# A change to a kernel

A Trainium2 kernel in raw Bass. Each change is traced through the code before it is run; then its result is given, and at the end why.

## The inputs

From the reference program:

~~~python
kernel_name = 'mk_xattn_seq_d1_seqx_r2_9019f8'
~~~

The reference program's inputs, by name, type and shape:

~~~text
x: float32 [8, 1024, 1024]
ctx_2048: float32 [8, 64, 1024]
mask_BxS2_bf1: bool [8, 64]
L0_xattn_Wq: float32 [1024, 1024]
L0_xattn_Wk: float32 [1024, 1024]
L0_xattn_Wv: float32 [1024, 1024]
L0_xattn_Wo: float32 [1024, 1024]
L0_xattn_ln_gamma: float32 [1024]
L0_xattn_ln_beta: float32 [1024]
L0_xattn_gate: float32 [1]
~~~

## The kernel

This version passes the check below.

~~~python
from contextlib import ExitStack
import concourse.bass as bass
from concourse import mybir
ALU = mybir.AluOpType
ACT = mybir.ActivationFunctionType
AX = mybir.AxisListType
F32 = mybir.dt.float32
F32R = mybir.dt.float32r
U8 = mybir.dt.uint8
P = 128
EPS = 1e-5
HEAD = 64
def xattn_kernel(nc, x, x_t, ctx_x, mask, wq_t, wk_t, wv_t, wo_t, gamma, beta, gate, out):
    rows, D = x.shape
    B, S = mask.shape
    T = rows // B
    TB = 512
    NBLK = T // TB
    NC = D // P
    UNITS = NBLK * NC
    TILES = T // P
    TPB = TB // P
    CT = B * S // P
    G = NC // 2
    GROUPS = TPB * 2
    WSLOTS = 4
    SCORES_LAG, TRANSPOSE_LAG, VALUES_LAG, STORE_LAG = 1, 2, 3, 4
    assert NBLK == 2 and NC == 8 and CT == 4 and B * S == TB
    k_scr = nc.dram_tensor("k_scratch", [P, NC, B * S], F32, kind="Internal").ap()
    vhi_scr = nc.dram_tensor("v_hi_scratch", [B * S, D], F32, kind="Internal").ap()
    vlo_scr = nc.dram_tensor("v_lo_scratch", [B * S, D], F32, kind="Internal").ap()
    ot_scr = nc.dram_tensor("o_t_scratch", [B * D, T], F32, kind="Internal").ap()
    with ExitStack() as ctx:
        def sb(name, shape, dt=F32):
            return ctx.enter_context(nc.sbuf_tensor(name, shape, dt))
        def sem(name):
            return ctx.enter_context(nc.semaphore(name))
        def sems(name, n):
            return [sem(f"{name}{i}") for i in range(n)]
        banks = ctx.enter_context(nc.psum_tensor("banks", [P, 8, 512], F32))
        w_hi = sb("w_hi", [P, NC, D], F32R)
        w_lo = sb("w_lo", [P, NC, D], F32R)
        act_in = sb("act_in", [P, NC, TB])
        act_hi = sb("act_hi", [P, 2, NC, TB], F32R)
        act_lo = sb("act_lo", [P, 2, NC, TB], F32R)
        w_stage = sb("w_stage", [P, WSLOTS, D])
        k_diag = sb("k_diag", [P, NC, P])
        v_diag_hi = sb("v_diag_hi", [P, NC, P], F32R)
        v_diag_lo = sb("v_diag_lo", [P, NC, P], F32R)
        q_t = sb("q_t", [P, 2, TB])
        probs = sb("probs", [P, 4, TB])
        p_hi = sb("p_hi", [P, 2, TB], F32R)
        p_lo = sb("p_lo", [P, 2, TB], F32R)
        o_t = sb("o_t", [P, 2, TB])
        ident = sb("ident", [P, P])
        mask_u8 = sb("mask_u8", [P, B, S], U8)
        mask_bias = sb("mask_bias", [P, B, S])
        gamma_s = sb("gamma_s", [P, NC])
        beta_s = sb("beta_s", [P, NC])
        gate_s = sb("gate_s", [P, 1])
        tanh_gate = sb("tanh_gate", [P, 1])
        neg_half = sb("neg_half", [P, 1])
        stats = sb("stats", [P, CT, 2, 6])
        mean_var = sb("mean_var", [P, CT, 2])
        var_eps = sb("var_eps", [P, CT])
        rstd = sb("rstd", [P, CT])
        neg_max = sb("neg_max", [P, 2, GROUPS])
        row_sum = sb("row_sum", [P, 2, GROUPS])
        row_rec = sb("row_rec", [P, 2, GROUPS])
        ctx_n = act_in[:].rearrange("p c t -> p (c t)").rearrange("p (i d) -> p i d", i=CT)
        a_hi, a_lo = act_hi[:, 1], act_lo[:, 1]
        ring_hi = act_hi[:, 0].rearrange("p c t -> p (c t)").rearrange("p (s d) -> p s d", s=WSLOTS)
        ring_lo = act_lo[:, 0].rearrange("p c t -> p (c t)").rearrange("p (s d) -> p s d", s=WSLOTS)
        stage_slots = w_stage[:].rearrange("p s (h t) -> p (s h) t", h=2)
        v_out_hi = [stage_slots[:, i, :] for i in range(2 * CT)]
        v_out_lo = [probs[:, i, :] for i in range(4)] + [o_t[:, i, :] for i in range(2)] + \
                   [p_hi[:, i, :].bitcast(F32) for i in range(2)]
        res = [probs[:, 0:2, :], probs[:, 2:4, :], q_t[:, :, :], o_t[:, :, :]]
        consts_in = sem("consts_in")
        ident_zero = sem("ident_zero")
        ident_made = sem("ident_made")
        diag_zeroed = sem("diag_zeroed")
        mask_step = sem("mask_step")
        gate_ready = sem("gate_ready")
        ctx_in = sems("ctx_in", CT)
        stats_made = sem("stats_made")
        mean_made = sem("mean_made")
        var_added = sem("var_added")
        rstd_made = sem("rstd_made")
        normed = sem("normed")
        a_transposed = sem("a_transposed")
        a_scaled = sem("a_scaled")
        a_hi_made = sem("a_hi_made")
        a_lo_made = sem("a_lo_made")
        w_in = sems("w_in", WSLOTS)
        w_hi_made = sem("w_hi_made")
        kv_lo_made = sem("kv_lo_made")
        qo_lo_made = sem("qo_lo_made")
        k_done = sem("k_done")
        wv_used = sem("wv_used")
        k_copied = sem("k_copied")
        k_stored = sems("k_stored", 4)
        v_hi_copied = sem("v_hi_copied")
        v_lo_copied = sem("v_lo_copied")
        v_stored = sem("v_stored")
        k_in = sems("k_in", G)
        v_in = sems("v_in", G)
        act_loaded = sems("act_loaded", NC)
        act_hi_made = sem("act_hi_made")
        act_lo_made = sem("act_lo_made")
        q_done = sem("q_done")
        q_copied = sem("q_copied")
        scores_done = sem("scores_done")
        masked = sem("masked")
        max_done = sem("max_done")
        shifted = sem("shifted")
        exp_done = sem("exp_done")
        sum_done = sem("sum_done")
        rec_done = sem("rec_done")
        probs_done = sem("probs_done")
        p_transposed = sem("p_transposed")
        p_hi_made = sem("p_hi_made")
        p_lo_made = sem("p_lo_made")
        o_done = sem("o_done")
        o_copied = sem("o_copied")
        o_stored = sems("o_stored", 2)
        res_in = sems("res_in", 4)
        out_done = sem("out_done")
        out_added = sem("out_added")
        out_stored = sems("out_stored", 4)
        def wait(eng, s, value):
            if not isinstance(value, int) or value > 0:
                eng.wait_ge(s, value)
        def steps(b, lags):
            for j in range(UNITS):
                for stage, lag in lags:
                    ju = j - lag
                    if ju >= 0:
                        stage(b, ju)
                    elif not isinstance(b, int) or b > 0:
                        stage(b - 1, ju + UNITS)
        def last_steps(lags):
            for j in range(max(lag for _, lag in lags)):
                for stage, lag in lags:
                    if j < lag:
                        stage(B - 1, j - lag + UNITS)
        def all_batches(eng, lags):
            steps(0, lags)
            with eng.Fori(1, B - 1) as b:
                steps(b, lags)
            steps(B - 1, lags)
            last_steps(lags)
        def weight_chunk(w):
            c = w % NC
            return (wk_t, wv_t, wq_t, wo_t)[w // NC][c * P:(c + 1) * P, :]
        def split_target(w):
            if NC <= w < 2 * NC:
                return ring_hi[:, w % WSLOTS, :], ring_lo[:, w % WSLOTS, :]
            return w_hi[:, w % NC, :], w_lo[:, w % NC, :]
        block = ctx.enter_context(nc.Block())
        @block.sync
        def _(sp):
            def load_weight(w):
                if w - WSLOTS >= 2 * NC:
                    sp.wait_ge(qo_lo_made, w - WSLOTS - 2 * NC + 1)
                else:
                    wait(sp, kv_lo_made, w - WSLOTS + 1)
                sp.dma_start(w_stage[:, w % WSLOTS, :], weight_chunk(w)).then_inc(w_in[w % WSLOTS], 16)
            def load_act(b, blk, c, src):
                sp.dma_start(act_in[:, c, :], src[bass.ds(b * D + c * P, P), blk * TB:(blk + 1) * TB]
                             ).then_inc(act_loaded[c], 16)
            def load_k(b, q):
                for h in range(2):
                    r = slice(h * HEAD, (h + 1) * HEAD)
                    sp.dma_start(k_diag[r, 2 * q:2 * q + 2, r],
                                 k_scr[r, 2 * q:2 * q + 2, bass.ds(b * S, S)]).then_inc(k_in[q], 16)
            def load_v(b, q):
                for h in range(2):
                    r = slice(h * HEAD, (h + 1) * HEAD)
                    for diag, scr in ((v_diag_hi, vhi_scr), (v_diag_lo, vlo_scr)):
                        src = scr[bass.ds(b * S, S), 2 * q * P:(2 * q + 2) * P].rearrange(
                            "s (g e) -> s g e", g=2)[:, :, r]
                        sp.dma_start(diag[r, 2 * q:2 * q + 2, r].bitcast(F32), src).then_inc(v_in[q], 16)
            for i in range(CT):
                sp.dma_start(ctx_n[:, i, :], ctx_x[i * P:(i + 1) * P, :]).then_inc(ctx_in[i], 16)
            sp.dma_start(gamma_s[:], gamma).then_inc(consts_in, 16)
            sp.dma_start(beta_s[:], beta).then_inc(consts_in, 16)
            sp.dma_start(gate_s[:], gate.partition_broadcast(P)).then_inc(consts_in, 16)
            sp.dma_start(mask_u8[:], mask.partition_broadcast(P)).then_inc(consts_in, 16)
            for w in range(13):
                load_weight(w)
            for p in range(NC):
                sp.wait_ge(k_copied, p + 1)
                sp.dma_start(k_scr[:, p, :], probs[:, p % 4, :]).then_inc(k_stored[p % 4], 16)
            sp.wait_ge(a_transposed, NC)
            for c in range(NC):
                load_act(0, 0, c, x_t)
            for w in range(13, 24):
                load_weight(w)
            for s in k_stored:
                sp.wait_ge(s, 32)
            sp.wait_ge(diag_zeroed, 3)
            for q in range(G):
                load_k(0, q)
            for c in range(NC):
                sp.wait_ge(act_lo_made, c + 1)
                load_act(0, 1, c, x_t)
            for i in range(2 * CT):
                sp.wait_ge(v_lo_copied, i + 1)
                r, cols = slice(i // 2 * P, (i // 2 + 1) * P), slice(i % 2 * 512, (i % 2 + 1) * 512)
                sp.dma_start(vhi_scr[r, cols], v_out_hi[i]).then_inc(v_stored, 16)
                sp.dma_start(vlo_scr[r, cols], v_out_lo[i]).then_inc(v_stored, 16)
            sp.wait_ge(v_stored, 64 * CT)
            for q in range(G):
                load_v(0, q)
            for w in range(24, 24 + WSLOTS):
                load_weight(w)
            def store_o(b, j):
                u = b * UNITS + j
                sp.wait_ge(o_copied, u + 1)
                sp.dma_start(ot_scr[bass.ds(b * D + j % NC * P, P), j // NC * TB:(j // NC + 1) * TB],
                             o_t[:, j % 2, :]).then_inc(o_stored[j % 2], 16)
            def load_next_kv(b, j):
                if j < NC or j % 2 == 0 or (isinstance(b, int) and b == B - 1):
                    return
                sp.wait_ge(o_done, b * UNITS + j + 1)
                load_k(b + 1, (j - NC) // 2)
                load_v(b + 1, (j - NC) // 2)
            def load_block_after_next(b, j):
                blk, c = j // NC, j % NC
                sp.wait_ge(act_lo_made, (b * NBLK + blk + 1) * NC + c + 1)
                if isinstance(b, int) and b == B - 1:
                    sp.wait_ge(o_stored[c % 2], 16 * ((blk * NC + c) // 2 + 1))
                    load_act(0, blk, c, ot_scr)
                else:
                    load_act(b + 1, blk, c, x_t)
            all_batches(sp, [(load_block_after_next, 0), (store_o, STORE_LAG), (load_next_kv, STORE_LAG)])
            for w in range(24 + WSLOTS, 32):
                load_weight(w)
            for s in o_stored:
                sp.wait_ge(s, 16 * B * UNITS // 2)
            def load_res(b, j):
                v = b * TILES + j
                if isinstance(b, int) and b == 0 and j < 4:
                    sp.wait_ge(p_transposed, B * UNITS)
                else:
                    sp.wait_ge(out_stored[j % 4], 16 * (b * (TILES // 4) + j // 4))
                sp.dma_start(res[j % 4], x[bass.ds(v * P, P), :].rearrange("p (a n) -> p a n", a=2)
                             ).then_inc(res_in[j % 4], 16)
            def load_out_block(b, j):
                blk = j // TPB
                if isinstance(b, int) and b == B - 1:
                    return
                for c in (2 * (j % TPB), 2 * (j % TPB) + 1):
                    sp.wait_ge(act_lo_made, ((B + b) * NBLK + blk + 1) * NC + c + 1)
                    load_act(b + 1, blk, c, ot_scr)
            def store_out(b, j):
                v = b * TILES + j
                sp.wait_ge(out_added, v + 1)
                sp.dma_start(out[bass.ds(v * P, P), :].rearrange("p (a n) -> p a n", a=2), res[j % 4]
                             ).then_inc(out_stored[j % 4], 16)
            def out_batch(b):
                last = isinstance(b, int) and b == B - 1
                for j in range(TILES):
                    if j + 2 < TILES:
                        load_res(b, j + 2)
                    elif not last:
                        load_res(b + 1, j + 2 - TILES)
                    load_out_block(b, j)
                    store_out(b, j)
            load_res(0, 0)
            load_res(0, 1)
            out_batch(0)
            with sp.Fori(1, B - 1) as b:
                out_batch(b)
            out_batch(B - 1)
            for s in out_stored:
                sp.wait_ge(s, 16 * B * TILES // 4)
        @block.gpsimd
        def _(pool):
            nc.gpsimd.memset(ident[:], 0.0).then_inc(ident_zero, 1)
            pool.wait_ge(ident_zero, 1)
            nc.gpsimd.affine_select(out=ident[:], in_=ident[:], compare_op=ALU.not_equal, fill=1.0, base=0,
                                    pattern=[[-1, P]], channel_multiplier=1).then_inc(ident_made, 1)
            nc.gpsimd.memset(neg_half[:], -0.5).then_inc(ident_zero, 1)
            pool.wait_ge(ident_zero, 2)
            for i in range(CT):
                pool.wait_ge(var_added, i + 1)
                nc.gpsimd.tensor_tensor(rstd[:, i:i + 1], var_eps[:, i:i + 1], neg_half[:], ALU.pow
                                        ).then_inc(rstd_made, 1)
            for w in range(2 * NC):
                if w == NC:
                    nc.gpsimd.memset(k_diag[:], 0.0).then_inc(diag_zeroed, 1)
                    nc.gpsimd.memset(v_diag_hi[:].bitcast(F32), 0.0).then_inc(diag_zeroed, 1)
                    nc.gpsimd.memset(v_diag_lo[:].bitcast(F32), 0.0).then_inc(diag_zeroed, 1)
                hi, lo = split_target(w)
                pool.wait_ge(w_hi_made, w + 1)
                nc.gpsimd.tensor_tensor(lo, w_stage[:, w % WSLOTS, :], hi.bitcast(F32), ALU.subtract
                                        ).then_inc(kv_lo_made, 1)
            def split_lo(n, par, c):
                pool.wait_ge(act_hi_made, n * NC + c + 1)
                nc.gpsimd.tensor_tensor(act_lo[:, par, c, :], act_in[:, c, :], act_hi[:, par, c, :].bitcast(F32),
                                        ALU.subtract).then_inc(act_lo_made, 1)
            for c in range(NC):
                split_lo(0, 0, c)
            def normalise(b, j):
                u = b * UNITS + j
                pr = probs[:, j % 4, :].rearrange("p (g s) -> p g s", s=S)
                rec = row_rec[:, j % 2, :].unsqueeze(2).to_broadcast([P, GROUPS, S])
                pool.wait_ge(rec_done, u + 1)
                nc.gpsimd.tensor_tensor(pr, pr, rec, ALU.mult).then_inc(probs_done, 1)
            def split_next(b, j):
                split_lo(b * NBLK + j // NC + 1, (j // NC + 1) % 2, j % NC)
            all_batches(pool, [(split_next, 0), (normalise, TRANSPOSE_LAG)])
            def out_batch(b):
                for j in range(TILES):
                    blk = j // TPB
                    if isinstance(b, int) and b == B - 1 and blk == 1:
                        continue
                    for c in (2 * (j % TPB), 2 * (j % TPB) + 1):
                        split_lo((B + b) * NBLK + blk + 1, (blk + 1) % 2, c)
            with pool.Fori(0, B - 1) as b:
                out_batch(b)
            out_batch(B - 1)
        @block.scalar
        def _(act):
            def split_weight_hi(w):
                act.wait_ge(w_in[w % WSLOTS], 16 * (w // WSLOTS + 1))
                if NC + WSLOTS <= w < 2 * NC:
                    act.wait_ge(wv_used, w - NC - WSLOTS + 1)
                elif w == 2 * NC:
                    act.wait_ge(k_done, 2)
                nc.scalar.copy(split_target(w)[0], w_stage[:, w % WSLOTS, :]).then_inc(w_hi_made, 1)
            def split_hi(n, par, c):
                nc.scalar.copy(act_hi[:, par, c, :], act_in[:, c, :]).then_inc(act_hi_made, 1)
            for w in range(WSLOTS):
                split_weight_hi(w)
            act.wait_ge(consts_in, 64)
            nc.scalar.activation(tanh_gate[:], gate_s[:], ACT.Tanh).then_inc(gate_ready, 1)
            for c in range(NC):
                act.wait_ge(a_scaled, c + 1)
                nc.scalar.copy(a_hi[:, c, :], q_t[:, c % 2, :]).then_inc(a_hi_made, 1)
                if c < NC - WSLOTS:
                    split_weight_hi(WSLOTS + c)
            def copy_k(half):
                act.wait_ge(k_done, half + 1)
                for p in range(4 * half, 4 * half + 4):
                    if p >= 4:
                        act.wait_ge(k_stored[p % 4], 16)
                    nc.scalar.mul(probs[:, p % 4, :], banks[:, p, :], HEAD ** -0.5).then_inc(k_copied, 1)
            copy_k(0)
            for w in range(NC, NC + WSLOTS):
                split_weight_hi(w)
            copy_k(1)
            for w in range(NC + WSLOTS, 3 * NC):
                split_weight_hi(w)
            for c in range(NC):
                act.wait_ge(act_loaded[c], 16)
                act.wait_ge(wv_used, 5 + c // 2)
                split_hi(0, 0, c)
            act.wait_ge(wv_used, NC)
            act.wait_ge(qo_lo_made, NC)
            for i in range(2 * CT):
                nc.scalar.copy(v_out_hi[i].bitcast(F32R), banks[:, i, :]).then_inc(v_hi_copied, 1)
            def copy_q(b, j):
                u = b * UNITS + j
                act.wait_ge(q_done, u + 1)
                wait(act, scores_done, u - 1)
                nc.scalar.copy(q_t[:, j % 2, :], banks[:, j % 2, :]).then_inc(q_copied, 1)
            def split_next(b, j):
                n = b * NBLK + j // NC
                act.wait_ge(act_loaded[j % NC], 16 * (n + 2))
                if j % NC == 0:
                    if isinstance(b, int) and b == 0 and j == 0:
                        act.wait_ge(wv_used, NC)
                    else:
                        act.wait_ge(q_done, n * NC)
                split_hi(n + 1, (j // NC + 1) % 2, j % NC)
            def exponential(b, j):
                u = b * UNITS + j
                act.wait_ge(shifted, u + 1)
                nc.scalar.activation(probs[:, j % 4, :], probs[:, j % 4, :], ACT.Exp).then_inc(exp_done, 1)
            def split_p_hi(b, j):
                u = b * UNITS + j
                act.wait_ge(p_transposed, u + 1)
                wait(act, o_done, u - 1)
                if isinstance(b, int) and b == 0 and j == 0:
                    act.wait_ge(v_stored, 64 * CT)
                nc.scalar.copy(p_hi[:, j % 2, :], banks[:, 4 + j % 2, :]).then_inc(p_hi_made, 1)
            def copy_o(b, j):
                u = b * UNITS + j
                act.wait_ge(o_done, u + 1)
                wait(act, o_stored[j % 2], b * (16 * UNITS // 2) + 16 * (j // 2))
                nc.scalar.copy(o_t[:, j % 2, :], banks[:, 6 + j % 2, :]).then_inc(o_copied, 1)
            all_batches(act, [(copy_q, 1), (split_p_hi, VALUES_LAG), (split_next, 0),
                              (copy_o, STORE_LAG), (exponential, SCORES_LAG)])
            act.wait_ge(q_done, B * UNITS)
            for w in range(24, 32):
                split_weight_hi(w)
            def out_batch(b):
                for j in range(TILES):
                    blk = j // TPB
                    if isinstance(b, int) and b == B - 1 and blk == 1:
                        continue
                    n = (B + b) * NBLK + blk
                    for c in (2 * (j % TPB), 2 * (j % TPB) + 1):
                        act.wait_ge(act_loaded[c], 16 * (n + 2))
                        if c == 0:
                            if isinstance(b, int) and b == 0 and j == 0:
                                act.wait_ge(q_done, B * UNITS)
                            else:
                                act.wait_ge(out_done, (b * NBLK + blk) * TPB)
                        split_hi(n + 1, (blk + 1) % 2, c)
            out_batch(0)
            with act.Fori(1, B - 1) as b:
                out_batch(b)
            out_batch(B - 1)
        @block.vector
        def _(dve):
            def normalise_context(i):
                dve.wait_ge(rstd_made, i + 1)
                nc.vector.tensor_scalar(ctx_n[:, i, :], ctx_n[:, i, :], mean_var[:, i, 0:1], rstd[:, i:i + 1],
                                        ALU.subtract, ALU.mult).then_inc(normed, 1)
            for i in range(CT):
                dve.wait_ge(ctx_in[i], 16)
                for h in range(2):
                    nc.vector.bn_stats(stats[:, i, h, :], ctx_n[:, i, h * 512:(h + 1) * 512]).then_inc(stats_made, 1)
                dve.wait_ge(stats_made, 2 * i + 2)
                nc.vector.bn_aggr(mean_var[:, i, :], stats[:, i, :, :]).then_inc(mean_made, 1)
                dve.wait_ge(mean_made, i + 1)
                nc.vector.tensor_scalar(var_eps[:, i:i + 1], mean_var[:, i, 1:2], EPS, None, ALU.add
                                        ).then_inc(var_added, 1)
                if i > 0:
                    normalise_context(i - 1)
            normalise_context(CT - 1)
            def split_weight_lo(w):
                hi, lo = split_target(w)
                dve.wait_ge(w_hi_made, w + 1)
                nc.vector.tensor_tensor(lo, w_stage[:, w % WSLOTS, :], hi.bitcast(F32), ALU.subtract
                                        ).then_inc(qo_lo_made, 1)
            dve.wait_ge(consts_in, 64)
            for c in range(NC):
                dve.wait_ge(a_transposed, c + 1)
                if c >= 2:
                    dve.wait_ge(a_lo_made, c - 1)
                nc.vector.tensor_scalar(q_t[:, c % 2, :], banks[:, 4 + c % 4, :], gamma_s[:, c:c + 1], beta_s[:, c:c + 1],
                                        ALU.mult, ALU.add).then_inc(a_scaled, 1)
                dve.wait_ge(a_hi_made, c + 1)
                nc.vector.tensor_tensor(a_lo[:, c, :], q_t[:, c % 2, :], a_hi[:, c, :].bitcast(F32), ALU.subtract
                                        ).then_inc(a_lo_made, 1)
            bias_flat, mask_flat = mask_bias[:], mask_u8[:]
            nc.vector.tensor_scalar(bias_flat, mask_flat, -1.0, 3e38, ALU.add, ALU.mult).then_inc(mask_step, 1)
            dve.wait_ge(mask_step, 1)
            nc.vector.tensor_scalar(bias_flat, bias_flat, 3e38, None, ALU.mult).then_inc(mask_step, 1)
            for w in range(2 * NC, 3 * NC):
                split_weight_lo(w)
            for s in k_stored:
                dve.wait_ge(s, 32)
            for i in range(2 * CT):
                dve.wait_ge(v_hi_copied, i + 1)
                nc.vector.tensor_tensor(v_out_lo[i].bitcast(F32R), banks[:, i, :], v_out_hi[i],
                                        ALU.subtract).then_inc(v_lo_copied, 1)
            def split_p_lo(b, j):
                u = b * UNITS + j
                dve.wait_ge(p_hi_made, u + 1)
                nc.vector.tensor_tensor(p_lo[:, j % 2, :], banks[:, 4 + j % 2, :], p_hi[:, j % 2, :].bitcast(F32),
                                        ALU.subtract).then_inc(p_lo_made, 1)
            def grouped(j):
                return probs[:, j % 4, :].rearrange("p (g s) -> p g s", s=S)
            def sum_rows(b, j):
                u = b * UNITS + j
                dve.wait_ge(exp_done, u + 1)
                nc.vector.reduce_sum(row_sum[:, j % 2, :], grouped(j), AX.X).then_inc(sum_done, 1)
            def invert_sums(b, j):
                u = b * UNITS + j
                dve.wait_ge(sum_done, u + 1)
                wait(dve, probs_done, u - 1)
                nc.vector.reciprocal(row_rec[:, j % 2, :], row_sum[:, j % 2, :]).then_inc(rec_done, 1)
            def mask_scores(b, j):
                u = b * UNITS + j
                dve.wait_ge(scores_done, u + 1)
                wait(dve, p_transposed, u - 3)
                if isinstance(b, int) and b == 0 and j == 0:
                    dve.wait_ge(v_stored, 64 * CT)
                bias = mask_bias[:, bass.ds(b, 1), :].to_broadcast([P, GROUPS, S])
                scores = banks[:, 2 + j % 2, :].rearrange("p (g s) -> p g s", s=S)
                nc.vector.tensor_tensor(grouped(j), scores, bias, ALU.add).then_inc(masked, 1)
            def row_max(b, j):
                u = b * UNITS + j
                dve.wait_ge(masked, u + 1)
                nc.vector.tensor_reduce(neg_max[:, j % 2, :], grouped(j), AX.X, ALU.max, negate=True
                                        ).then_inc(max_done, 1)
            def shift(b, j):
                u = b * UNITS + j
                dve.wait_ge(max_done, u + 1)
                top = neg_max[:, j % 2, :].unsqueeze(2).to_broadcast([P, GROUPS, S])
                nc.vector.tensor_tensor(grouped(j), grouped(j), top, ALU.add).then_inc(shifted, 1)
            all_batches(dve, [(sum_rows, TRANSPOSE_LAG), (split_p_lo, VALUES_LAG), (invert_sums, TRANSPOSE_LAG),
                              (mask_scores, SCORES_LAG), (row_max, SCORES_LAG), (shift, SCORES_LAG)])
            for w in range(24, 32):
                split_weight_lo(w)
            def out_batch(b):
                for j in range(TILES):
                    v = b * TILES + j
                    if isinstance(b, int) and b == 0 and j == 0:
                        dve.wait_ge(gate_ready, 1)
                    dve.wait_ge(out_done, v + 1)
                    dve.wait_ge(res_in[j % 4], 16 * (b * (TILES // 4) + j // 4 + 1))
                    k = 2 * (j % 4)
                    nc.vector.scalar_tensor_tensor(out=res[j % 4], in0=banks[:, k:k + 2, :], scalar=tanh_gate[:, 0:1],
                                                   in1=res[j % 4], op0=ALU.mult, op1=ALU.add).then_inc(out_added, 1)
            out_batch(0)
            with dve.Fori(1, B - 1) as b:
                out_batch(b)
            out_batch(B - 1)
        @block.tensor
        def _(pe):
            def product(to, w_parts, m_parts, first, last):
                (wh, wl), (mh, ml) = w_parts, m_parts
                pe.matmul(to, wl, mh, start=first, stop=False)
                pe.matmul(to, wh, ml, start=False, stop=False)
                return pe.matmul(to, wh, mh, start=False, stop=last)
            pe.wait_ge(ident_made, 1)
            def transpose_context(c):
                if c >= 4:
                    pe.wait_ge(a_scaled, c - 3)
                for i in range(CT):
                    if c == 0:
                        pe.wait_ge(normed, i + 1)
                    t = pe.transpose(banks[:, 4 + c % 4, i * P:(i + 1) * P], ctx_n[:, i, c * P:(c + 1) * P], ident[:])
                t.then_inc(a_transposed, 1)
            def k_chunk(half, c):
                if half == 0:
                    pe.wait_ge(kv_lo_made, c + 1)
                    pe.wait_ge(a_lo_made, c + 1)
                for p in range(4 * half, 4 * half + 4):
                    cols = slice(p * P, (p + 1) * P)
                    m = product(banks[:, p, :], (w_hi[:, c, cols], w_lo[:, c, cols]),
                                (a_hi[:, c, :], a_lo[:, c, :]), c == 0, c == NC - 1)
                if c == NC - 1:
                    m.then_inc(k_done, 1)
            for c in range(4):
                transpose_context(c)
            for c in range(NC):
                k_chunk(0, c)
                if c < 4:
                    transpose_context(4 + c)
            for c in range(NC):
                k_chunk(1, c)
            for c in range(NC):
                w = NC + c
                pe.wait_ge(kv_lo_made, w + 1)
                for i in range(2 * CT):
                    if c == 0:
                        pe.wait_ge(k_copied, i + 1)
                    rows_, cols = slice(i // 2 * P, (i // 2 + 1) * P), slice(i % 2 * 512, (i % 2 + 1) * 512)
                    m = product(banks[:, i, :], (a_hi[:, c, rows_], a_lo[:, c, rows_]),
                                (ring_hi[:, w % WSLOTS, cols], ring_lo[:, w % WSLOTS, cols]), c == 0, c == NC - 1)
                m.then_inc(wv_used, 1)
            def q_part(b, j, chunks):
                u, blk, p = b * UNITS + j, j // NC, j % NC
                n = b * NBLK + blk
                if 0 in chunks:
                    wait(pe, q_copied, u - 1)
                    if isinstance(b, int) and b == 0 and j < 2:
                        pe.wait_ge(v_lo_copied, j + 1)
                    if isinstance(b, int) and b == 0 and j == 0:
                        pe.wait_ge(qo_lo_made, NC)
                for c in chunks:
                    if p == 0:
                        pe.wait_ge(act_lo_made, n * NC + c + 1)
                    cols = slice(p * P, (p + 1) * P)
                    m = product(banks[:, j % 2, :], (w_hi[:, c, cols], w_lo[:, c, cols]),
                                (act_hi[:, blk, c, :], act_lo[:, blk, c, :]), c == 0, c == NC - 1)
                if NC - 1 in chunks:
                    m.then_inc(q_done, 1)
            def q_first(b, j):
                q_part(b, j, range(0, NC // 2))
            def q_second(b, j):
                q_part(b, j, range(NC // 2, NC))
            def scores(b, j):
                u, p = b * UNITS + j, j % NC
                pe.wait_ge(q_copied, u + 1)
                wait(pe, masked, u - 1)
                if isinstance(b, int) and b == 0 and j < 2:
                    pe.wait_ge(v_lo_copied, 3 + j)
                if j < NC and p % 2 == 0:
                    pe.wait_ge(k_in[p // 2], 32 * b + 32)
                for t in range(TPB):
                    cols = slice(t * P, (t + 1) * P)
                    m = pe.matmul(banks[:, 2 + j % 2, cols], q_t[:, j % 2, cols], k_diag[:, p, :],
                                  start=True, stop=True)
                m.then_inc(scores_done, 1)
            def transpose_p(b, j):
                u = b * UNITS + j
                pe.wait_ge(probs_done, u + 1)
                wait(pe, p_lo_made, u - 1)
                if isinstance(b, int) and b == 0 and j < 2:
                    pe.wait_ge(v_lo_copied, 5 + j)
                for t in range(TPB):
                    cols = slice(t * P, (t + 1) * P)
                    m = pe.transpose(banks[:, 4 + j % 2, cols], probs[:, j % 4, cols], ident[:])
                m.then_inc(p_transposed, 1)
            def values(b, j):
                u, p = b * UNITS + j, j % NC
                pe.wait_ge(p_lo_made, u + 1)
                wait(pe, o_copied, u - 1)
                if isinstance(b, int) and b == 0 and j < 2:
                    pe.wait_ge(v_lo_copied, 7 + j)
                if j < NC and p % 2 == 0:
                    pe.wait_ge(v_in[p // 2], 64 * b + 64)
                product(banks[:, 6 + j % 2, :], (v_diag_hi[:, p, :], v_diag_lo[:, p, :]),
                        (p_hi[:, j % 2, :], p_lo[:, j % 2, :]), True, True).then_inc(o_done, 1)
            all_batches(pe, [(q_first, 0), (scores, SCORES_LAG), (values, VALUES_LAG), (q_second, 0),
                             (transpose_p, TRANSPOSE_LAG)])
            def out_batch(b):
                for j in range(TILES):
                    v, blk, t = b * TILES + j, j // TPB, j % TPB
                    n = (B + b) * NBLK + blk
                    first = isinstance(b, int) and b == 0 and j == 0
                    wait(pe, out_added, v - 3)
                    if first:
                        pe.wait_ge(o_copied, B * UNITS)
                    for c in range(NC):
                        if t == 0:
                            pe.wait_ge(act_lo_made, n * NC + c + 1)
                        if first:
                            pe.wait_ge(qo_lo_made, NC + c + 1)
                        rows_ = slice(t * P, (t + 1) * P)
                        for h in range(2):
                            cols = slice(h * 512, (h + 1) * 512)
                            m = product(banks[:, 2 * (j % 4) + h, :],
                                        (act_hi[:, blk, c, rows_], act_lo[:, blk, c, rows_]),
                                        (w_hi[:, c, cols], w_lo[:, c, cols]), c == 0, c == NC - 1)
                    m.then_inc(out_done, 1)
            out_batch(0)
            with pe.Fori(1, B - 1) as b:
                out_batch(b)
            out_batch(B - 1)
def kernel(x, ctx_2048, mask_BxS2_bf1, L0_xattn_Wq, L0_xattn_Wk, L0_xattn_Wv, L0_xattn_Wo,
           L0_xattn_ln_gamma, L0_xattn_ln_beta, L0_xattn_gate):
    import numpy as np
    import concourse.bacc as bacc
    from concourse.bass_utils import run_bass_kernel_spmd
    x = np.asarray(x)
    b, t, d = x.shape
    def laid(a):
        return np.ascontiguousarray(a)
    arrays = {
        "x": laid(x.reshape(b * t, d)),
        "x_t": laid(x.transpose(0, 2, 1).reshape(b * d, t)),
        "ctx_x": laid(np.asarray(ctx_2048).reshape(-1, d)),
        "mask": laid(np.asarray(mask_BxS2_bf1)),
        "wq_t": laid(np.asarray(L0_xattn_Wq).T),
        "wk_t": laid(np.asarray(L0_xattn_Wk).T),
        "wv_t": laid(np.asarray(L0_xattn_Wv).T),
        "wo_t": laid(np.asarray(L0_xattn_Wo).T),
        "gamma": laid(np.asarray(L0_xattn_ln_gamma).reshape(-1, P).T),
        "beta": laid(np.asarray(L0_xattn_ln_beta).reshape(-1, P).T),
        "gate": laid(np.asarray(L0_xattn_gate)),
    }
    nc = bacc.Bacc("TRN2", target_bir_lowering=False, num_devices=1)
    args = [nc.dram_tensor(name, a.shape, mybir.dt.from_np(a.dtype), kind="ExternalInput").ap()
            for name, a in arrays.items()]
    out = nc.dram_tensor("out", (b * t, d), F32, kind="ExternalOutput").ap()
    xattn_kernel(nc, *args, out)
    r = run_bass_kernel_spmd(nc, [arrays], core_ids=[0])
    return r.results[0]["out"].reshape(b, t, d)
~~~

## The check

Each version is built for the chip and then run in the instruction-level simulator with its race detector on. The run must end, and the outputs must be finite and agree with the reference within bounds. A version can fail by a data race, a semaphore race, a deadlock, NaN or inf, wrong values, a read of memory that it has not written, or a refusal by the build. The simulator fills memory that was never written with NaN and refuses most reads of bytes that still belong to an earlier tile.

## Change 1, to the kernel above

~~~diff
--- before.py
+++ after.py
@@ -102,7 +102,7 @@
         k_stored = sems("k_stored", 4)
         v_hi_copied = sem("v_hi_copied")
         v_lo_copied = sem("v_lo_copied")
-        v_stored = sem("v_stored")
+        v_stored = sems("v_stored", 8)
         k_in = sems("k_in", G)
         v_in = sems("v_in", G)
         act_loaded = sems("act_loaded", NC)
@@ -139,17 +139,17 @@
                         stage(b, ju)
                     elif not isinstance(b, int) or b > 0:
                         stage(b - 1, ju + UNITS)
-        def last_steps(lags):
+        def all_batches(eng, lags, between=lambda j: None):
+            steps(0, lags)
+            with eng.Fori(1, B - 1) as b:
+                steps(b, lags)
+            steps(B - 1, lags)
             for j in range(max(lag for _, lag in lags)):
                 for stage, lag in lags:
                     if j < lag:
                         stage(B - 1, j - lag + UNITS)
-        def all_batches(eng, lags):
-            steps(0, lags)
-            with eng.Fori(1, B - 1) as b:
-                steps(b, lags)
-            steps(B - 1, lags)
-            last_steps(lags)
+                between(j)
+        WO_CHUNKS = {0: range(0, 3), 1: range(3, 6), 2: range(6, NC)}
         def weight_chunk(w):
             c = w % NC
             return (wk_t, wv_t, wq_t, wo_t)[w // NC][c * P:(c + 1) * P, :]
@@ -202,15 +202,19 @@
             sp.wait_ge(diag_zeroed, 3)
             for q in range(G):
                 load_k(0, q)
-            for c in range(NC):
-                sp.wait_ge(act_lo_made, c + 1)
-                load_act(0, 1, c, x_t)
+            def load_second_block(chunks):
+                for c in chunks:
+                    sp.wait_ge(act_lo_made, c + 1)
+                    load_act(0, 1, c, x_t)
+            load_second_block(range(0, NC // 2))
             for i in range(2 * CT):
                 sp.wait_ge(v_lo_copied, i + 1)
                 r, cols = slice(i // 2 * P, (i // 2 + 1) * P), slice(i % 2 * 512, (i % 2 + 1) * 512)
-                sp.dma_start(vhi_scr[r, cols], v_out_hi[i]).then_inc(v_stored, 16)
-                sp.dma_start(vlo_scr[r, cols], v_out_lo[i]).then_inc(v_stored, 16)
-            sp.wait_ge(v_stored, 64 * CT)
+                sp.dma_start(vhi_scr[r, cols], v_out_hi[i]).then_inc(v_stored[i], 16)
+                sp.dma_start(vlo_scr[r, cols], v_out_lo[i]).then_inc(v_stored[i], 16)
+            load_second_block(range(NC // 2, NC))
+            for s in v_stored:
+                sp.wait_ge(s, 32)
             for q in range(G):
                 load_v(0, q)
             for w in range(24, 24 + WSLOTS):
@@ -234,9 +238,8 @@
                     load_act(0, blk, c, ot_scr)
                 else:
                     load_act(b + 1, blk, c, x_t)
-            all_batches(sp, [(load_block_after_next, 0), (store_o, STORE_LAG), (load_next_kv, STORE_LAG)])
-            for w in range(24 + WSLOTS, 32):
-                load_weight(w)
+            all_batches(sp, [(load_block_after_next, 0), (store_o, STORE_LAG), (load_next_kv, STORE_LAG)],
+                        lambda j: [load_weight(w) for w in {0: (28, 29, 30), 1: (31,)}.get(j, ())])
             for s in o_stored:
                 sp.wait_ge(s, 16 * B * UNITS // 2)
             def load_res(b, j):
@@ -354,14 +357,20 @@
             copy_k(1)
             for w in range(NC + WSLOTS, 3 * NC):
                 split_weight_hi(w)
-            for c in range(NC):
-                act.wait_ge(act_loaded[c], 16)
-                act.wait_ge(wv_used, 5 + c // 2)
-                split_hi(0, 0, c)
+            def split_first_block(chunks):
+                for c in chunks:
+                    act.wait_ge(act_loaded[c], 16)
+                    act.wait_ge(wv_used, 5 + c // 2)
+                    split_hi(0, 0, c)
+            def copy_v_hi(banks_):
+                for i in banks_:
+                    nc.scalar.copy(v_out_hi[i].bitcast(F32R), banks[:, i, :]).then_inc(v_hi_copied, 1)
+            split_first_block(range(0, NC - 2))
             act.wait_ge(wv_used, NC)
             act.wait_ge(qo_lo_made, NC)
-            for i in range(2 * CT):
-                nc.scalar.copy(v_out_hi[i].bitcast(F32R), banks[:, i, :]).then_inc(v_hi_copied, 1)
+            copy_v_hi(range(0, 1))
+            split_first_block(range(NC - 2, NC))
+            copy_v_hi(range(1, 2 * CT))
             def copy_q(b, j):
                 u = b * UNITS + j
                 act.wait_ge(q_done, u + 1)
@@ -384,19 +393,22 @@
                 u = b * UNITS + j
                 act.wait_ge(p_transposed, u + 1)
                 wait(act, o_done, u - 1)
-                if isinstance(b, int) and b == 0 and j == 0:
-                    act.wait_ge(v_stored, 64 * CT)
+                if isinstance(b, int) and b == 0 and j < 2:
+                    act.wait_ge(v_stored[6 + j], 32)
                 nc.scalar.copy(p_hi[:, j % 2, :], banks[:, 4 + j % 2, :]).then_inc(p_hi_made, 1)
             def copy_o(b, j):
                 u = b * UNITS + j
                 act.wait_ge(o_done, u + 1)
                 wait(act, o_stored[j % 2], b * (16 * UNITS // 2) + 16 * (j // 2))
+                if isinstance(b, int) and b == 0 and j < 2:
+                    act.wait_ge(v_stored[4 + j], 32)
                 nc.scalar.copy(o_t[:, j % 2, :], banks[:, 6 + j % 2, :]).then_inc(o_copied, 1)
+            def split_wo_hi(j):
+                act.wait_ge(q_done, B * UNITS)
+                for c in WO_CHUNKS.get(j, ()):
+                    split_weight_hi(3 * NC + c)
             all_batches(act, [(copy_q, 1), (split_p_hi, VALUES_LAG), (split_next, 0),
-                              (copy_o, STORE_LAG), (exponential, SCORES_LAG)])
-            act.wait_ge(q_done, B * UNITS)
-            for w in range(24, 32):
-                split_weight_hi(w)
+                              (copy_o, STORE_LAG), (exponential, SCORES_LAG)], split_wo_hi)
             def out_batch(b):
                 for j in range(TILES):
                     blk = j // TPB
@@ -480,8 +492,8 @@
                 u = b * UNITS + j
                 dve.wait_ge(scores_done, u + 1)
                 wait(dve, p_transposed, u - 3)
-                if isinstance(b, int) and b == 0 and j == 0:
-                    dve.wait_ge(v_stored, 64 * CT)
+                if isinstance(b, int) and b == 0 and j < 4:
+                    dve.wait_ge(v_stored[j], 32)
                 bias = mask_bias[:, bass.ds(b, 1), :].to_broadcast([P, GROUPS, S])
                 scores = banks[:, 2 + j % 2, :].rearrange("p (g s) -> p g s", s=S)
                 nc.vector.tensor_tensor(grouped(j), scores, bias, ALU.add).then_inc(masked, 1)
@@ -496,9 +508,8 @@
                 top = neg_max[:, j % 2, :].unsqueeze(2).to_broadcast([P, GROUPS, S])
                 nc.vector.tensor_tensor(grouped(j), grouped(j), top, ALU.add).then_inc(shifted, 1)
             all_batches(dve, [(sum_rows, TRANSPOSE_LAG), (split_p_lo, VALUES_LAG), (invert_sums, TRANSPOSE_LAG),
-                              (mask_scores, SCORES_LAG), (row_max, SCORES_LAG), (shift, SCORES_LAG)])
-            for w in range(24, 32):
-                split_weight_lo(w)
+                              (mask_scores, SCORES_LAG), (row_max, SCORES_LAG), (shift, SCORES_LAG)],
+                        lambda j: [split_weight_lo(3 * NC + c) for c in WO_CHUNKS[j]])
             def out_batch(b):
                 for j in range(TILES):
                     v = b * TILES + j
@@ -611,28 +622,33 @@
                     pe.wait_ge(v_in[p // 2], 64 * b + 64)
                 product(banks[:, 6 + j % 2, :], (v_diag_hi[:, p, :], v_diag_lo[:, p, :]),
                         (p_hi[:, j % 2, :], p_lo[:, j % 2, :]), True, True).then_inc(o_done, 1)
+            def out_tile(b, j, chunks):
+                v, blk, t = b * TILES + j, j // TPB, j % TPB
+                n = (B + b) * NBLK + blk
+                if 0 in chunks:
+                    if isinstance(b, int) and b == 0 and j < 4:
+                        pe.wait_ge((q_copied, masked, p_lo_made, o_copied)[j], B * UNITS)
+                    else:
+                        pe.wait_ge(out_added, v - 3)
+                for c in chunks:
+                    if t == 0:
+                        pe.wait_ge(act_lo_made, n * NC + c + 1)
+                    if isinstance(b, int) and b == 0 and j == 0:
+                        pe.wait_ge(qo_lo_made, NC + c + 1)
+                    rows_ = slice(t * P, (t + 1) * P)
+                    for h in range(2):
+                        cols = slice(h * 512, (h + 1) * 512)
+                        m = product(banks[:, 2 * (j % 4) + h, :],
+                                    (act_hi[:, blk, c, rows_], act_lo[:, blk, c, rows_]),
+                                    (w_hi[:, c, cols], w_lo[:, c, cols]), c == 0, c == NC - 1)
+                if NC - 1 in chunks:
+                    m.then_inc(out_done, 1)
             all_batches(pe, [(q_first, 0), (scores, SCORES_LAG), (values, VALUES_LAG), (q_second, 0),
-                             (transpose_p, TRANSPOSE_LAG)])
+                             (transpose_p, TRANSPOSE_LAG)], lambda j: out_tile(0, 0, WO_CHUNKS[j]))
             def out_batch(b):
                 for j in range(TILES):
-                    v, blk, t = b * TILES + j, j // TPB, j % TPB
-                    n = (B + b) * NBLK + blk
-                    first = isinstance(b, int) and b == 0 and j == 0
-                    wait(pe, out_added, v - 3)
-                    if first:
-                        pe.wait_ge(o_copied, B * UNITS)
-                    for c in range(NC):
-                        if t == 0:
-                            pe.wait_ge(act_lo_made, n * NC + c + 1)
-                        if first:
-                            pe.wait_ge(qo_lo_made, NC + c + 1)
-                        rows_ = slice(t * P, (t + 1) * P)
-                        for h in range(2):
-                            cols = slice(h * 512, (h + 1) * 512)
-                            m = product(banks[:, 2 * (j % 4) + h, :],
-                                        (act_hi[:, blk, c, rows_], act_lo[:, blk, c, rows_]),
-                                        (w_hi[:, c, cols], w_lo[:, c, cols]), c == 0, c == NC - 1)
-                    m.then_inc(out_done, 1)
+                    if not (isinstance(b, int) and b == 0 and j == 0):
+                        out_tile(b, j, range(NC))
             out_batch(0)
             with pe.Fori(1, B - 1) as b:
                 out_batch(b)
~~~

### Trace

1. Hunks in order.
 - `v_stored` becomes eight semaphores.
 - `last_steps` folds into `all_batches`, with a `between(j)` call after each tail step. `WO_CHUNKS` is {0,1,2}, {3,4,5}, {6,7}.
 - SP: the second activation block's loads split 4 + 4 around the V stores. The V stores increment `v_stored[i]`, and all eight are awaited at 32.
 - SP tail: weights 28, 29, 30 after tail step 0, and 31 after step 1.
 - ACT: `split_first_block` as 0..5 and 6..7 around the copy of bank 0. `split_p_hi` waits `v_stored[6+j]`, `copy_o` waits `v_stored[4+j]`. Wo high halves move into the tail.
 - DVE: `mask_scores` waits `v_stored[j]` for j < 4. Wo low halves move into the tail.
 - PE: `out_tile(0,0,...)` is cut in three inside the tail. Tiles 0..3 get one wait each from `(q_copied, masked, p_lo_made, o_copied)`.

2. Semaphore total. Summing the declarations gives about 88, with seven added. The Trainium skill's overview gives the 256 on the core, of which some are reserved, and this fits. No SBUF or PSUM shape grows.

3. Which bytes does each `v_stored[i]` protect? `v_out_lo` is probs 0..3 for i = 0..3, o_t 0..1 for i = 4, 5, and p_hi 0..1 for i = 6, 7. First writers afterwards:
 - `mask_scores(0,j)` writes probs[j] for j = 0..3 and waits `v_stored[j]` at 32.
 - `copy_o(0,j)` writes o_t[j] after `v_stored[4+j]`.
 - `split_p_hi(0,j)` writes p_hi[j] after `v_stored[6+j]`.
 Each semaphore receives exactly two DMAs, 16 + 16 = 32, so 32 means both landed. This respects the DMA page's warning that only the full count shows that data has landed. Unit 4 reuses probs[0] after `p_transposed` at 1, which follows unit 0's chain. `exponential` and `normalise` follow `shifted` and `rec_done`, hence the same wait.

4. `v_out_hi[i]` lies in `w_stage`. The next writer is `load_weight(24)`, issued by SP after `for s in v_stored: sp.wait_ge(s, 32)`. `load_v` sits behind the same loop, so the DRAM scratch is complete before it is read.

5. ACT's reordering over the ring. `act_hi[:,0,c]` overlays ring slot c//2, whose last Wv use has count 5 + c//2. For c = 5 the wait is 7 (slot 2); for c = 6, 7 it is 8. Those lines are kept. Bank 0's copy follows `wv_used` 8 and `qo_lo_made` 8, so the matmuls have ended and stage slots 0..3 are free. Copies 1..7 stand behind the same waits. Pool's `split_lo(0,0,6)` waits `act_hi_made` 7, which is incremented between the bank 0 and bank 1 copies. It needs nothing later.

6. Can the split of the second-block loads lock? SP needs `act_lo_made` 1..4, then `v_lo_copied` 1..8, then `act_lo_made` 5..8. DVE produces all eight `v_lo_copied` before its batches, needing only `v_hi_copied` and `k_stored`. ACT produces all eight `v_hi_copied` before its batches. ACT's `split_next(0,4)` waits `act_loaded[4]` at 32, which SP issues after those. DVE's `mask_scores(0,0)` waits for stores that SP issues without needing any batch step. No cycle. `act_loaded[c]` cannot reach 32 before ACT's wait at 16, because the second load follows `act_lo_made` c+1.

7. Tail trip counts. The largest lag is 4 on SP and ACT, 3 on DVE and PE, 2 on Pool. PE and DVE therefore index `WO_CHUNKS[j]` with 0, 1, 2 only. ACT and SP use `.get`, so their step 3 yields nothing. Pool uses the default.

8. Tail step 0, last batch.
 - PE: scores(15), values(13), transpose(14), then tile 0 chunks 0..2. It waits `q_copied` at 16B, `act_lo_made` at 16B+1..3 and `qo_lo_made` 9..11.
 - ACT: copy_q(15), split_p_hi(13), copy_o(12), exponential(15), then weights 24..26. These were loaded before the batches.
 - DVE: sum(14), p_lo(13), invert(14), mask, max and shift of 15, then low halves 24..26.
 - SP: store_o(12), then loads 28, 29, 30 on `qo_lo_made` 9, 10, 11.
 ACT's stages need PE's scores(15), which precede tile 0. PE's values(13) need p_lo(13), which precedes DVE's weight splits. `act_lo_made` 16B+c+1 comes from `split_next(B-1, 8+c)` on Pool, inside its steady steps. Step 0 completes.

9. Step 1.
 - ACT: split_p_hi(14), needing transpose(14), issued by PE before chunk work; copy_o(13), needing values(13); then weights 27, 28, 29, the last two loaded by SP in step 0.
 - DVE: sum(15), p_lo(14), invert(15), then lows 27..29.
 - PE: values(14), transpose(15) on `probs_done` 16B, then chunks 3..5 on `qo_lo_made` 12..14.
 - SP: store_o(13), then weight 31 on `qo_lo_made` 12, which is weight 27.
 Does weight 27 on ACT need anything from SP beyond step 0? No; it was preloaded. No cycle.

10. Step 2. ACT does split_p_hi(15), copy_o(14) and weights 30, 31. DVE does p_lo(15) and lows 30, 31. PE does values(15) and chunks 6, 7, and increments `out_done` because 7 is in range(6,8). SP's store_o(14) waits `o_copied`, whose producer is ACT's copy_o(14), ahead of its weights. Weight 31 was requested in SP's step 1. Step 3 has only copy_o(15) and store_o(15). It closes.

11. Are old weights overwritten too soon? Every Wo high copy follows `act.wait_ge(q_done, B * UNITS)`, after the last Q matmul. Low splits follow `w_hi_made`, hence the same event. A stage slot is reloaded only after the low split of w-4, which itself followed the high copy.

12. PSUM. Tile 0 writes banks 0 and 1, whose last reader is `copy_q(15)`, covered by `q_copied`. Its open accumulation is interleaved with writes only in banks 4..7. Per the PSUM page, a first matmul clears written-bits only in its own bank, so the partial sums survive. Chunk 0 alone starts and chunk 7 alone stops. Tile 1 uses banks 2, 3, last read by masking. Tile 2 uses banks 4, 5, last read by the p_lo subtract, which itself waits for p_hi. Tile 3 uses banks 6, 7, last read by `copy_o`. Tile 4 waits `out_added` 1, and the general v-3 matches four bank pairs.

13. Activations under tile 0. It reads parity 0 (n = 2B). The next write of parity 0 on ACT waits `out_done` at 4, after tiles 0..3. Parity 1 is written at n = 2B+1 after `q_done` at 16B. `out_batch` skips only b = 0, j = 0, so `out_done` stays one per tile in order.

14. Residual buffers. `load_res` still waits `p_transposed` at 16B. The last transpose follows scores(15) on PE, so q_t is free too. The `o_stored` loop precedes it for o_t. DVE's `out_added` for tile 0 comes after its tail, so no cycle arises.

15. Weighing. No fault was met. The riskiest new access is tile 0's write to banks 0 and 1 amid the attention tail while Wo replaces Wq. It is closed by `(q_copied, ...)[j], B * UNITS` and `qo_lo_made` NC+c+1. The per-slot `v_stored` mapping comes next and matches slot for slot. A pass is forecast.

Verdict before the run: it passes the check (chance of passing: 92 in 100).

### Result

The version passed the check.

## Why change 1 passed

A near version deadlocked:

~~~text
DeadlockException: Deadlock detected!
simulate(): machine quiescent with 43 timeline(s) still parked — deadlock:
  core 0 I-1577: parked on SemWait { wait: SyncWait { sync_type: semaphore, id: 159, ant_name: Some("act_hi_made"), wait_mode: sem_ge_reg, wait_value: None, wait_reg: Some("Pool_tmp_1574") }, receive_overhead_ns: 35 }
  core 0 I-2513: parked on SemWait { wait: SyncWait { sync_type: semaphore, id: 122, ant_name: Some("w_in3"), wait_mode: sem_ge_imm, wait_value: Some(128), wait_reg: None }, receive_overhead_ns: 8 }
[cut]
~~~

From that version to this one:

~~~diff
--- before.py
+++ after.py
@@ -240,5 +240,5 @@
                     load_act(b + 1, blk, c, x_t)
             all_batches(sp, [(load_block_after_next, 0), (store_o, STORE_LAG), (load_next_kv, STORE_LAG)],
-                        lambda j: load_weight(24 + WSLOTS + j))
+                        lambda j: [load_weight(w) for w in {0: (28, 29, 30), 1: (31,)}.get(j, ())])
             for s in o_stored:
                 sp.wait_ge(s, 16 * B * UNITS // 2)
~~~

The place that could most easily break is the attention tail, where SP's weight loads interleave with `store_o`. ACT's tail step 2 does `copy_o` of unit 14 and then splits weights 30 and 31. Weight 31 needs `w_in[3]` at 16 * (31 // 4 + 1) = 128. ACT reaches `copy_o` of unit 15 only in step 3.

The line that keeps this right is `{0: (28, 29, 30), 1: (31,)}.get(j, ())`. SP requests weight 31 in step 1, waiting for `qo_lo_made` at 12. That is weight 27's low half, which DVE makes in its own step 1.

The near version called `load_weight(24 + WSLOTS + j)`, so weight 31 came in step 3, behind `store_o` of unit 15. That store waits for `o_copied` at 16B, and its producer stands behind the weight 31 split on ACT. The cycle is closed, and the message's park on `w_in3` at 128 is this wait. The Pool park on `act_hi_made` is likely downstream. The other parked timelines are cut.

The rule comes from the code: each engine block stops at its first unmet wait, so a load must stand ahead of any SP wait whose producer follows that load's consumer.

On a chip. No chip run of this version is shown, and a pass in the simulator leaves that open.

The trace in hindsight. The forecast was right. Steps 8 to 10 decided it, step 10 above all: weight 31 "was requested in SP's step 1", while `store_o` of unit 14 needs only the `copy_o` ahead of ACT's weights. Step 9 gives the matching wait, `qo_lo_made` 12. The semaphore count of 88 in step 2 recounts exactly. Step 15 ranked tile 0's banks as the riskiest access, whereas the near version broke on the load order; that order was nevertheless traced. The pass settles, for the simulator, the tail's order and the split `v_stored` waits.

To carry over. When weight loads are moved into a pipeline's tail, compare for each load the step in which its consumer waits with the step in which the loading queue reaches it. Check that no store ahead of the load waits for work that stands behind that consumer.
